# A change to a kernel

A Trainium2 kernel in Tile for eight cores. Each change is traced through the code before it is run; then its result is given, and at the end why.

## The inputs

From the reference program:

~~~python
kernel_name = 'mk_prb_d1_jaxref_r4_92c536'
~~~

The reference program's inputs, by name, type and shape, before any split over the cores:

~~~text
L0_attn_x: bfloat16 [4, 1024, 256]
L0_attn_W_qkv: bfloat16 [256, 768]
L0_attn_b_qkv: bfloat16 [768]
L0_attn_W_out: bfloat16 [256, 256]
L0_attn_b_out: bfloat16 [256]
L0_ffn_w_gate: bfloat16 [16, 256]
L0_ffn_w1_e: bfloat16 [16, 128, 256]
L0_ffn_w3_e: bfloat16 [16, 128, 256]
L0_ffn_w2_e: bfloat16 [16, 256, 128]
L0_ffn_w1_s: bfloat16 [256, 256]
L0_ffn_w3_s: bfloat16 [256, 256]
L0_ffn_w2_s: bfloat16 [256, 256]
~~~

## The kernel

This version passes the check below. Lines that stand in the diff are not repeated here, as marked.

~~~python
# ... lines 1 to 3 stand in the diff
import concourse.tile as tile
from concourse import mybir
AF = mybir.ActivationFunctionType
# ... lines 7 to 39 stand in the diff
    cb_np, cf_np, tb_np = _tables()
    cb_d = nc.inline_tensor(cb_np, name="cbt")
    cf_d = nc.inline_tensor(cf_np, name="cft")
    tb_d = nc.inline_tensor(tb_np, name="ropet")
    x2 = ins["L0_attn_x"][0]
    wqkv, bqkv = ins["L0_attn_W_qkv"], ins["L0_attn_b_qkv"]
    wout, bout = ins["L0_attn_W_out"], ins["L0_attn_b_out"]
    wg = ins["L0_ffn_w_gate"]
# ... lines 48 to 101 stand in the diff
        for q in range(4):
            nc.sync.dma_start_transpose(out=w1T[:, :, q * 512 : (q + 1) * 512], in_=w1f[q * 512 : (q + 1) * 512, :])
            nc.sync.dma_start_transpose(out=w3T[:, :, q * 512 : (q + 1) * 512], in_=w3f[q * 512 : (q + 1) * 512, :])
            nc.sync.dma_start_transpose(
# ... lines 106 to 141 stand in the diff
                if k == 0:
# ... lines 143 to 318 stand in the diff
                        for q in range(2):
                            nc.tensor.matmul(
# ... lines 321 to 330 stand in the diff
                    nc.vector.tensor_tensor(
                        out=on[:, q, g * 64 : (g + 1) * 64].rearrange("p (j d) -> p j d", d=16), in0=pv[:, :, q, 0:16],
# ... lines 333 to 340 stand in the diff
                nc.vector.tensor_copy(out=oT[:], in_=pt2[:])
                for k in range(2):
                    nc.tensor.matmul(y[:, q, :], lhsT=oT[:, k, :], rhs=wo[:, k, :], start=False, stop=(k == 1), skip_group_check=True)
            nc.vector.tensor_tensor(out=mine[c][:], in0=y[:], in1=xres[:, 2 * c : 2 * c + 2, :], op=OP.add)
            with tc.collective(replica_groups=[list(range(8))], shared_outs=[every[c][:]], sems=1) as cc:
                (recv,) = cc.sems
                inc = cc.remote_dma_broadcast_einops(every[c][:], mine[c][:].rearrange("p q f -> p (q f)"), remote_sem=recv, repeat="R p f -> S p R f")
                cc.wait_inc(recv, inc, acquire=[every[c][:]])
            ov = out[:, :, :].rearrange("b t f -> (b t) f").rearrange("(r c q p) f -> c p r q f", r=8, c=2, q=2)
            for q in range(2):
                nc.sync.dma_start(out=ov[c][:, :, q, :], in_=every[c][:, :, q * 256 : (q + 1) * 256])
~~~

## The check

Each version is built for the chip and then run in the instruction-level simulator with its race detector on. The run must end, and the outputs must be finite and agree with the reference within bounds. A version can fail by a data race, a semaphore race, a deadlock, NaN or inf, wrong values, a read of memory that it has not written, or a refusal by the build. The simulator fills memory that was never written with NaN and refuses most reads of bytes that still belong to an earlier tile. Tile gives a tile its slot at its first write; tiles of one tag take their slots in the order in which the code first writes them, while other ready work may be reordered; a deadlock over slots is found when the kernel is built.

## Change 1, to the kernel above

~~~diff
--- before.py
+++ after.py
@@ -1,3 +1,4 @@
+import contextlib
 import numpy as np
 import ml_dtypes
 import concourse.bass as bass
@@ -7,33 +8,41 @@
 OP = mybir.AluOpType
 BF = mybir.dt.bfloat16
 F32 = mybir.dt.float32
+I32 = mybir.dt.int32
 AX = mybir.AxisListType
-C0 = 60.0
+ET = mybir.EngineType
+C0 = 54.0
+BMAX = 128.0
+MMAX = 10.0
 def input_shard_spec():
     return {"L0_attn_x": (("core_a", "core_b"), None, None)}
+NCB = 128 + 4 * 128 + 8 + 16
 def _tables():
     bf = ml_dtypes.bfloat16
-    cb = np.zeros((128, 128 + 128 + 4), np.float32)
+    cb = np.zeros((128, NCB), np.float32)
     cb[:, :128] = np.eye(128)
-    for j in range(4):
-        for r in range(16):
-            cb[32 * j + r, 128 + 32 * j + r] = 1.0
-            cb[32 * j + 16 + r, 128 + 32 * j + r] = 1.0
-            cb[32 * j + r, 256 + j] = 1.0
+    for gg in range(2):
+        for j in range(4):
+            for r in range(16):
+                src = 16 * (4 * gg + j)
+                cb[src + r, 128 + gg * 256 + 32 * j + r] = 1.0
+                rot, sg = (r + 8, -1.0) if r < 8 else (r - 8, 1.0)
+                cb[src + rot, 128 + gg * 256 + 128 + 32 * j + r] = sg
+                cb[src + r, 640 + 4 * gg + j] = 1.0
+                cb[32 * j + r, 648 + gg * 8 + 4 * gg + j] = 1.0
     cf = np.zeros((128, 16), np.float32)
     for v in range(4):
         cf[32 * v : 32 * v + 32, v] = 1.0
         cf[32 * v + 16, 4] = -4.0 * C0
         cf[32 * v + 16, 5] = 1.0
+        cf[32 * v : 32 * v + 32, 6 + v] = -1.0
     inv = 1.0 / 10000.0 ** (np.arange(0, 16, 2, dtype=np.float64) / 16)
-    pos = np.arange(1536) % 1024
-    ang = pos[None, :] * inv[:, None]
+    ang = np.arange(1024)[None, :] * inv[:, None]
     cos, sin = np.cos(ang), np.sin(ang)
-    tb = np.zeros((128, 1536), np.float32)
-    for j in range(4):
-        for r in range(16):
-            tb[32 * j + r] = cos[r % 8]
-            tb[32 * j + 16 + r] = (-1.0 if r < 8 else 1.0) * sin[r % 8]
+    tb = np.zeros((128, 2, 1024), np.float32)
+    for p in range(128):
+        tb[p, 0] = cos[p % 8]
+        tb[p, 1] = sin[p % 8]
     return cb.astype(bf), cf, tb.astype(bf)
 def kernel(tc: tile.TileContext, ins: dict, outs: list) -> None:
     nc = tc.nc
@@ -48,54 +57,54 @@
     w1e, w3e, w2e = ins["L0_ffn_w1_e"], ins["L0_ffn_w3_e"], ins["L0_ffn_w2_e"]
     w1s, w3s, w2s = ins["L0_ffn_w1_s"], ins["L0_ffn_w3_s"], ins["L0_ffn_w2_s"]
     out = outs[0]
-    pid = nc.partition_id()
-    own = (pid % 2) * 512
-    oth = 512 - own
-    import contextlib
     with contextlib.ExitStack() as es:
         cp = es.enter_context(tc.sbuf_pool(name="const", bufs=1))
         wk = es.enter_context(tc.sbuf_pool(name="work", bufs=3))
         pp = es.enter_context(tc.psum_pool(name="ps", bufs=2))
         dp = es.enter_context(tc.tile_pool(name="dram", bufs=1, space=bass.MemoryType.DRAM))
-        def ps(shape, dtype, tag, bufs, name):
-            return pp.tile(shape, dtype, tag=tag, bufs=bufs, name=name)
+        BUFS = {"s": 2, "g": 1, "u": 1, "pv": 1, "y": 1}
+        def ps(shape, dtype, tag, name):
+            return pp.tile(shape, dtype, tag=tag, bufs=BUFS[tag], name=name)
         xt = cp.tile([128, 8, 256], BF, name="xt")
-        nc.sync.dma_start(out=xt[:, 0:4, :], in_=x2[bass.ds(own, 512), :].rearrange("(t p) c -> p t c", p=128))
-        nc.sync.dma_start(out=xt[:, 4:8, :], in_=x2[bass.ds(oth, 512), :].rearrange("(t p) c -> p t c", p=128))
+        for b in range(2):
+            nc.scalar.dma_start(out=xt[:, 4 * b : 4 * b + 4, :], in_=x2[b * 512 : (b + 1) * 512, :].rearrange("(t p) c -> p t c", p=128))
+        cb = cp.tile([128, NCB], BF, name="cb")
+        nc.sync.dma_start(out=cb[:], in_=cb_d[:, :])
+        brow = cp.tile([6, 128], BF, name="brow")
+        nc.sync.dma_start(out=brow[:], in_=bqkv[:].rearrange("(o n) -> o n", n=128))
+        cf = cp.tile([128, 16], F32, name="cf")
+        nc.sync.dma_start(out=cf[:], in_=cf_d[:, :])
         wn = cp.tile([128, 2, 768], BF, name="wn")
         nc.scalar.dma_start(out=wn[:], in_=wqkv[:, :].rearrange("(k p) n -> p k n", p=128))
-        cb = cp.tile([128, 260], BF, name="cb")
-        nc.scalar.dma_start(out=cb[:], in_=cb_d[:, :])
-        cf = cp.tile([128, 16], F32, name="cf")
-        nc.scalar.dma_start(out=cf[:], in_=cf_d[:, :])
-        tb = cp.tile([128, 1024], BF, name="tb")
-        nc.gpsimd.dma_start(out=tb[:], in_=tb_d[:, bass.ds(own, 1024)])
-        brow = cp.tile([1, 32, 32], BF, name="brow")
-        bsrc = bqkv[0:512].rearrange("(o h d) -> o h d", o=1, d=16)
-        nc.gpsimd.dma_start(out=brow[:, :, 0:16], in_=bsrc)
-        nc.gpsimd.dma_start(out=brow[:, :, 16:24], in_=bsrc[:, :, 8:16])
-        nc.gpsimd.dma_start(out=brow[:, :, 24:32], in_=bsrc[:, :, 0:8])
-        bvr = cp.tile([1, 512], BF, name="bvr")
-        nc.gpsimd.dma_start(out=bvr[:, 0:256], in_=bqkv[512:768].rearrange("(o n) -> o n", o=1))
-        nc.gpsimd.dma_start(out=bvr[:, 256:512], in_=bout[:].rearrange("(o n) -> o n", o=1))
+        tb = cp.tile([128, 2, 1024], BF, name="tb")
+        nc.scalar.dma_start(out=tb[:], in_=tb_d[:, :, :])
+        bor = cp.tile([1, 256], BF, name="bor")
+        nc.gpsimd.dma_start(out=bor[:], in_=bout[:].rearrange("(o n) -> o n", o=1))
         wo = cp.tile([128, 2, 256], BF, name="wo")
         nc.gpsimd.dma_start(out=wo[:], in_=wout[:, :].rearrange("(k p) n -> p k n", p=128))
+        pid = nc.partition_id()
+        half = pid % 2
+        own = half * 512
         ident = cb[:, 0:128]
-        sigma = cb[:, 128:256]
-        bm = cb[:, 256:260]
+        bm8 = cb[:, 640:648]
+        def sel(gg, s):
+            return cb[:, 128 + gg * 256 + s * 128 : 256 + gg * 256 + s * 128]
         ones = cp.tile([128, 128], BF, name="ones")
         nc.vector.memset(ones[:], 1.0)
+        epst = cp.tile([128, 1], F32, name="epst")
+        nc.vector.memset(epst[:], 1e-5)
+        warm = cp.tile([128, 1], F32, name="warm")
+        nc.scalar.activation(out=warm[:], in_=epst[:], func=AF.Sqrt)
         w1T = cp.tile([128, 2, 18 * 128], BF, name="w1T")
         w3T = cp.tile([128, 2, 18 * 128], BF, name="w3T")
         w2T = cp.tile([128, 18, 256], BF, name="w2T")
         wgT = cp.tile([128, 2, 16], BF, name="wgT")
         xrT = cp.tile([128, 2, 512], BF, name="xrT")
+        nc.sync.dma_start_transpose(out=xrT[:], in_=x2[bass.ds(own, 512), :])
+        nc.sync.dma_start_transpose(out=wgT[:], in_=wg[:, :])
         nc.sync.dma_start_transpose(out=w1T[:, :, 2048:2304], in_=w1s[:, :])
         nc.sync.dma_start_transpose(out=w3T[:, :, 2048:2304], in_=w3s[:, :])
         nc.sync.dma_start_transpose(out=w2T[:, 16:18, :], in_=w2s[:, :])
-        nc.sync.dma_start_transpose(out=wgT[:], in_=wg[:, :])
-        for i in range(4):
-            nc.sync.dma_start_transpose(out=xrT[:, :, i * 128 : (i + 1) * 128], in_=xt[:, i, :])
         w1f = w1e[:, :, :].rearrange("e f h -> (e f) h")
         w3f = w3e[:, :, :].rearrange("e f h -> (e f) h")
         w2f = w2e[:, :, :].rearrange("e h f -> (e h) f")
@@ -106,36 +115,29 @@
                 out=w2T[:, q * 4 : (q + 1) * 4, :].rearrange("p e h -> p (e h)").rearrange("p (o n) -> p o n", o=1),
                 in_=w2f[q * 1024 : (q + 1) * 1024, :],
             )
-        wqk = cp.tile([128, 2, 32, 32], BF, name="wqk")
-        wsrc = wn[:, :, 0:512].rearrange("p k (h d) -> p k h d", d=16)
-        for k in range(2):
-            nc.scalar.copy(out=wqk[:, k, :, 0:16], in_=wsrc[:, k])
-            nc.gpsimd.tensor_copy(out=wqk[:, k, :, 16:24], in_=wsrc[:, k, :, 8:16])
-            nc.gpsimd.tensor_copy(out=wqk[:, k, :, 24:32], in_=wsrc[:, k, :, 0:8])
-        wqkf = wqk[:].rearrange("p k h d -> p k (h d)")
+        pb = ps([128, 8], BF, "y", "pb")
+        nc.tensor.transpose(pb[:, 0:6], brow[:], ident[0:6, 0:6])
+        bcol = cp.tile([128, 8], F32, name="bcol")
+        nc.vector.tensor_copy(out=bcol[:, 0:6], in_=pb[:, 0:6])
         mv = cp.tile([128, 8, 2], F32, name="mv")
         rstd = cp.tile([128, 8], F32, name="rstd")
-        nmean = cp.tile([128, 8], F32, name="nmean")
-        epst = cp.tile([128, 1], F32, name="epst")
-        nc.vector.memset(epst[:], 1e-5)
         xn = cp.tile([128, 8, 256], BF, name="xn")
         xnT = cp.tile([128, 2, 1024], BF, name="xnT")
         for b in range(2):
+            sl = slice(4 * b, 4 * b + 4)
             for i in range(4 * b, 4 * b + 4):
                 st = wk.tile([128, 6], F32, name="st")
                 nc.vector.bn_stats(out=st[:], in_=xt[:, i, :])
                 nc.vector.bn_aggr(out=mv[:, i, :], in_=st[:])
-            sl = slice(4 * b, 4 * b + 4)
             nc.scalar.activation(out=rstd[:, sl], in_=mv[:, sl, 1], func=AF.Sqrt, bias=epst[:])
             nc.vector.reciprocal(out=rstd[:, sl], in_=rstd[:, sl])
-            nc.vector.tensor_scalar_mul(out=nmean[:, sl], in0=mv[:, sl, 0], scalar1=-1.0)
             for i in range(4 * b, 4 * b + 4):
                 nc.vector.tensor_scalar(
                     out=xn[:, i, :], in0=xt[:, i, :], scalar1=mv[:, i, 0:1], scalar2=rstd[:, i : i + 1],
                     op0=OP.subtract, op1=OP.mult,
                 )
             for k in range(2):
-                pt = ps([128, 512], BF, "gu", 2, "pt")
+                pt = ps([128, 512], BF, "g" if k == 0 else "u", "pt")
                 for i in range(4):
                     nc.tensor.transpose(pt[:, i * 128 : (i + 1) * 128], xn[:, 4 * b + i, k * 128 : (k + 1) * 128], ident)
                 dst = xnT[:, k, b * 512 : (b + 1) * 512]
@@ -143,176 +145,262 @@
                     nc.vector.tensor_copy(out=dst, in_=pt[:])
                 else:
                     nc.scalar.copy(out=dst, in_=pt[:])
-        pb = ps([128, 512], F32, "pv", 1, "pb")
-        browf = brow[:].rearrange("o h d -> o (h d)")
-        for g in range(8):
-            nc.tensor.matmul(pb[:, g : g + 1], lhsT=browf[:, g * 128 : (g + 1) * 128], rhs=ones[0:1, 0:1], start=True, stop=True)
-        bcol = cp.tile([128, 8], F32, name="bcol")
-        nc.vector.tensor_copy(out=bcol[:], in_=pb[:, 0:8])
+        xoT = cp.tile([128, 2, 512], BF, name="xoT")
+        nc.vector.tensor_copy(out=xoT[:], in_=xnT[:, :, bass.ds(own, 512)])
+        tq = cp.tile([128, 2, 512], BF, name="tq")
+        nc.gpsimd.dma_start(out=tq[:], in_=tb_d[:, :, bass.ds(own, 512)])
+        xo = cp.tile([128, 4, 256], BF, name="xo")
+        nc.gpsimd.dma_start(out=xo[:], in_=x2[bass.ds(own, 512), :].rearrange("(t p) c -> p t c", p=128))
+        mo = cp.tile([128, 4, 2], F32, name="mo")
+        nc.vector.tensor_copy(out=mo[:], in_=mv[:, bass.ds(half * 4, 4), :])
+        ro = cp.tile([128, 4], F32, name="ro")
+        nc.vector.tensor_copy(out=ro[:], in_=rstd[:, bass.ds(half * 4, 4)])
         Qz = cp.tile([128, 4, 4, 512], BF, name="Qz")
         Kf = cp.tile([128, 4, 1024], BF, name="Kf")
-        for g in range(4):
-            pq = ps([128, 2, 512], F32, "s", 2, "pq")
+        def prep(hg):
+            pk = ps([128, 2, 512], F32, "s", "pk")
+            kb = wk.tile([128, 1024], BF, name="kb", bufs=2)
+            for hf in range(2):
+                for k in range(2):
+                    nc.tensor.matmul(pk[:, hf, :], lhsT=wn[:, k, 256 + hg * 128 : 384 + hg * 128], rhs=xnT[:, k, hf * 512 : (hf + 1) * 512], start=(k == 0), stop=(k == 1))
+                nc.scalar.activation(out=kb[:, hf * 512 : (hf + 1) * 512], in_=pk[:, hf, :], func=AF.Identity, bias=bcol[:, 2 + hg : 3 + hg])
+            kr = wk.tile([128, 2, 1024], BF, name="kr", bufs=2)
+            for hf in range(2):
+                hs = slice(hf * 512, (hf + 1) * 512)
+                nc.vector.tensor_tensor(out=kr[:, :, hs], in0=kb[:, hs].unsqueeze(1).to_broadcast([128, 2, 512]), in1=tb[:, :, hs], op=OP.mult)
+            pq = ps([128, 512], F32, "g", "pq")
             for k in range(2):
-                nc.tensor.matmul(pq[:, 0, :], lhsT=wqkf[:, k, g * 128 : (g + 1) * 128], rhs=xnT[:, k, 0:512], start=(k == 0), stop=(k == 1))
-            qt_ = wk.tile([128, 512], BF, name="qt_")
-            nc.vector.scalar_tensor_tensor(out=qt_[:], in0=pq[:, 0, :], scalar=bcol[:, g : g + 1], in1=tb[:, 0:512], op0=OP.add, op1=OP.mult)
-            nc.tensor.matmul(pq[:, 1, :], lhsT=sigma, rhs=qt_[:], start=True, stop=True)
-            for j in range(4):
-                nc.vector.tensor_scalar(out=Qz[:, g, j, :], in0=pq[:, 1, :], scalar1=cf[:, 4:5], scalar2=cf[:, j : j + 1], op0=OP.add, op1=OP.mult)
-            pk = ps([128, 2, 512], F32, "s", 2, "pk")
-            kt_ = wk.tile([128, 1024], BF, name="kt_")
-            ks = wk.tile([128, 2], F32, name="ks")
-            for hf in range(2):
-                for k in range(2):
-                    nc.tensor.matmul(pk[:, hf, :], lhsT=wqkf[:, k, 512 + g * 128 : 512 + (g + 1) * 128], rhs=xnT[:, k, hf * 512 : (hf + 1) * 512], start=(k == 0), stop=(k == 1))
-                nc.vector.scalar_tensor_tensor(
-                    out=kt_[:, hf * 512 : (hf + 1) * 512], in0=pk[:, hf, :], scalar=bcol[:, 4 + g : 5 + g], in1=tb[:, hf * 512 : (hf + 1) * 512],
-                    op0=OP.add, op1=OP.mult, accum_out=ks[:, hf : hf + 1],
-                )
-            ksb = wk.tile([128, 2], BF, name="ksb")
-            nc.vector.tensor_copy(out=ksb[:], in_=ks[:])
-            pm = ps([128, 512], F32, "pv", 1, "pm")
-            for hf in range(2):
-                nc.tensor.matmul(pm[:, 0:1], lhsT=sigma, rhs=ksb[:, hf : hf + 1], start=(hf == 0), stop=(hf == 1))
-            mvec = wk.tile([128, 1], F32, name="mvec")
-            nc.vector.scalar_tensor_tensor(out=mvec[:], in0=pm[:, 0:1], scalar=-1.0 / 1024.0, in1=cf[:, 5:6], op0=OP.mult, op1=OP.add)
-            pk2 = ps([128, 2, 512], F32, "s", 2, "pk2")
-            for hf in range(2):
-                nc.tensor.matmul(pk2[:, hf, :], lhsT=sigma, rhs=kt_[:, hf * 512 : (hf + 1) * 512], start=True, stop=True)
-            nc.scalar.activation(out=Kf[:, g, :], in_=pk2[:].rearrange("p a b -> p (a b)"), func=AF.Identity, bias=mvec[:])
+                nc.tensor.matmul(pq[:], lhsT=wn[:, k, hg * 128 : (hg + 1) * 128], rhs=xoT[:, k, :], start=(k == 0), stop=(k == 1))
+            qb = wk.tile([128, 512], BF, name="qb", bufs=2)
+            nc.scalar.activation(out=qb[:], in_=pq[:], func=AF.Identity, bias=bcol[:, hg : hg + 1])
+            qr = wk.tile([128, 2, 512], BF, name="qr", bufs=2)
+            nc.vector.tensor_tensor(out=qr[:], in0=qb[:].unsqueeze(1).to_broadcast([128, 2, 512]), in1=tq[:], op=OP.mult)
+            sq = wk.tile([128, 1536], BF, name="sq", bufs=1)
+            nc.gpsimd.tensor_tensor(out=sq[:, 512:1536], in0=kb[:], in1=kb[:], op=OP.mult)
+            nc.gpsimd.tensor_tensor(out=sq[:, 0:512], in0=qb[:], in1=qb[:], op=OP.mult)
+            ksum = wk.tile([128, 2], F32, name="ksum", bufs=2)
+            for gg in range(2):
+                g = 2 * hg + gg
+                pk2 = ps([128, 2, 512], F32, "s", "pk2")
+                for hf in range(2):
+                    hs = slice(hf * 512, (hf + 1) * 512)
+                    for s in range(2):
+                        nc.tensor.matmul(pk2[:, hf, :], lhsT=sel(gg, s), rhs=kr[:, s, hs], start=(s == 0), stop=(s == 1))
+                nc.scalar.activation(out=Kf[:, g, :], in_=pk2[:].rearrange("p a b -> p (a b)"), func=AF.Identity, bias=cf[:, 5:6], accum_out=ksum[:, gg : gg + 1])
+                pq2 = ps([128, 512], F32, "u", "pq2")
+                for s in range(2):
+                    nc.tensor.matmul(pq2[:], lhsT=sel(gg, s), rhs=qr[:, s, :], start=(s == 0), stop=(s == 1))
+                Qf = wk.tile([128, 512], BF, name="Qf", bufs=2)
+                nc.vector.tensor_scalar(out=Qf[:], in0=pq2[:], scalar1=cf[:, 4:5], scalar2=None, op0=OP.add)
+                for j in range(4):
+                    eng = nc.gpsimd if (j == 3 or hg == 1) else nc.vector
+                    eng.tensor_scalar(out=Qz[:, g, j, :], in0=Qf[:], scalar1=cf[:, j : j + 1], scalar2=None, op0=OP.mult)
+            pn = ps([128, 512], F32, "y", "pn")
+            for i in range(12):
+                nc.tensor.matmul(pn[:, i * 8 : (i + 1) * 8], lhsT=sq[:, i * 128 : (i + 1) * 128], rhs=bm8, start=True, stop=True)
+            mx = wk.tile([128, 2, 8], BF, name="mx", bufs=1)
+            nc.vector.tensor_reduce(out=mx[:, 0, :], in_=pn[:, 0:32].rearrange("p (t h) -> p h t", h=8), axis=AX.X, op=OP.max)
+            nc.vector.tensor_reduce(out=mx[:, 1, :], in_=pn[:, 32:96].rearrange("p (t h) -> p h t", h=8), axis=AX.X, op=OP.max)
+            pnt = ps([8, 2, 128], BF, "y", "pnt")
+            for s in range(2):
+                nc.tensor.transpose(pnt[:, s, :], mx[:, s, :], ident)
+            mq = wk.tile([8, 4], F32, name="mq", bufs=1)
+            nc.vector.tensor_reduce(out=mq[:, 0:2], in_=pnt[:], axis=AX.X, op=OP.max)
+            ks2 = wk.tile([128, 2], BF, name="ks2", bufs=1)
+            kss = wk.tile([128, 2], F32, name="kss", bufs=1)
+            nc.vector.tensor_scalar(out=kss[:], in0=ksum[:], scalar1=BMAX / MMAX / 1024.0, scalar2=None, op0=OP.mult)
+            nc.vector.tensor_tensor(out=ks2[:], in0=kss[:], in1=kss[:], op=OP.mult)
+            pkb = ps([8, 8], F32, "y", "pkb")
+            for gg in range(2):
+                nc.tensor.matmul(pkb[:, 0:1], lhsT=cb[:, 648 + gg * 8 : 656 + gg * 8], rhs=ks2[:, gg : gg + 1], start=(gg == 0), stop=(gg == 1))
+            nc.vector.tensor_tensor(out=mq[:, 2:3], in0=mq[:, 1:2], in1=pkb[:, 0:1], op=OP.max)
+            nc.vector.tensor_tensor(out=mq[:, 3:4], in0=mq[:, 0:1], in1=mq[:, 2:3], op=OP.mult)
+            fl = wk.tile([8, 1], BF, name="fl", bufs=1)
+            nc.vector.tensor_scalar(out=fl[:], in0=mq[:, 3:4], scalar1=(4.0 * BMAX) ** 2, scalar2=None, op0=OP.is_lt)
+            pf = ps([1, 8], F32, "y", "pf")
+            nc.tensor.matmul(pf[:, 0:1], lhsT=fl[:], rhs=ones[0:8, 0:1], start=True, stop=True)
+            fi = cp.tile([1, 1], I32, name=f"fi{hg}")
+            nc.vector.tensor_copy(out=fi[:], in_=pf[:, 0:1])
+            good = nc.values_load(fi[0:1, 0:1], engines=[ET.PE, ET.DVE, ET.Pool, ET.Activation, ET.SP], min_val=0, max_val=8)
+            with tc.If(good < 8, preferred_fallthrough_block=False):
+                true_max(hg)
+        def true_max(hg):
+            idf = wk.tile([128, 128], F32, name="idf", bufs=1)
+            nc.gpsimd.tensor_copy(out=idf[:], in_=ident)
+            for gg in range(2):
+                g = 2 * hg + gg
+                M = wk.tile([128, 4, 128], F32, name="M", bufs=1)
+                nc.gpsimd.memset(M[:], 0.0)
+                for j in range(4):
+                    for qt in range(4):
+                        sp = ps([128, 2, 512], F32, "s", "sp")
+                        for hf in range(2):
+                            nc.tensor.matmul(sp[:, hf, :], lhsT=Qz[:, g, j, qt * 128 : (qt + 1) * 128], rhs=Kf[:, g, hf * 512 : (hf + 1) * 512], start=True, stop=True)
+                        nc.vector.tensor_reduce(out=M[:, qt, 32 * j + 16 : 32 * j + 17], in_=sp[:].rearrange("p a b -> p (a b)"), axis=AX.X, op=OP.max)
+                MT = ps([128, 512], F32, "g", "MT")
+                for qt in range(4):
+                    nc.tensor.transpose(MT[:, qt * 128 : (qt + 1) * 128], M[:, qt, :], idf[:])
+                for j in range(4):
+                    nc.vector.scalar_tensor_tensor(out=Qz[:, g, j, :], in0=MT[:], scalar=cf[:, 6 + j : 7 + j], in1=Qz[:, g, j, :], op0=OP.mult, op1=OP.add)
+        cbc = [cp.tile([128, 16, 256], BF, name=f"cbc{c}") for c in range(2)]
+        def gate():
+            pg = ps([128, 128], F32, "u", "pg")
+            for i in range(4):
+                for k in range(2):
+                    nc.tensor.matmul(pg[:, i * 16 : (i + 1) * 16], lhsT=xrT[:, k, i * 128 : (i + 1) * 128], rhs=wgT[:, k, :], start=(k == 0), stop=(k == 1))
+            for k in range(2):
+                nc.tensor.matmul(pg[:, 64:80], lhsT=ones[:], rhs=wgT[:, k, :], start=(k == 0), stop=(k == 1))
+            V, G = nc.vector, nc.gpsimd
+            pgs = cp.tile([128, 5, 16], F32, name="pgs")
+            V.tensor_copy(out=pgs[:], in_=pg[:, 0:80].rearrange("p (t e) -> p t e", e=16))
+            lg = cp.tile([128, 4, 16], F32, name="lg")
+            G.tensor_tensor(out=lg[:], in0=pgs[:, 4:5, :].to_broadcast([128, 4, 16]), in1=mo[:, :, 0:1].to_broadcast([128, 4, 16]), op=OP.mult)
+            G.tensor_tensor(out=lg[:], in0=pgs[:, 0:4, :], in1=lg[:], op=OP.subtract)
+            G.tensor_tensor(out=lg[:], in0=lg[:], in1=ro[:].unsqueeze(2).to_broadcast([128, 4, 16]), op=OP.mult)
+            nc.scalar.activation(out=lg[:], in_=lg[:], func=AF.Tanh, scale=0.5)
+            sc = cp.tile([128, 4, 4, 4], F32, name="sc")
+            scf = sc[:].rearrange("p t g e -> p (t g e)")
+            G.tensor_scalar(out=scf, in0=lg[:].rearrange("p t e -> p (t e)"), scalar1=0.5, scalar2=0.5, op0=OP.mult, op1=OP.add)
+            s2 = scf.rearrange("p (n a b) -> p n a b", a=2, b=2)
+            hi = cp.tile([128, 16, 2], F32, name="hi")
+            lo = cp.tile([128, 16, 2], F32, name="lo")
+            G.tensor_tensor(out=hi[:], in0=s2[:, :, :, 0], in1=s2[:, :, :, 1], op=OP.max)
+            G.tensor_tensor(out=lo[:], in0=s2[:, :, :, 0], in1=s2[:, :, :, 1], op=OP.min)
+            G.tensor_tensor(out=lo[:], in0=hi[:], in1=lo[:], op=OP.add)
+            gs = cp.tile([128, 4, 4], F32, name="gs")
+            gsf = gs[:].rearrange("p t g -> p (t g)")
+            gt1 = cp.tile([128, 16], F32, name="gt1")
+            G.tensor_tensor(out=gt1[:], in0=lo[:, :, 0], in1=lo[:, :, 1], op=OP.max)
+            G.tensor_tensor(out=gsf, in0=hi[:, :, 0], in1=hi[:, :, 1], op=OP.add)
+            G.tensor_tensor(out=gsf, in0=gsf, in1=gt1[:], op=OP.max)
+            rk = cp.tile([128, 4, 4], F32, name="rk")
+            cmp_ = cp.tile([128, 4, 4], F32, name="cmp_")
+            G.memset(rk[:], 0.0)
+            for a in range(4):
+                ga = gs[:, :, a : a + 1]
+                if a > 0:
+                    G.tensor_tensor(out=cmp_[:, :, 0:a], in0=ga.to_broadcast([128, 4, a]), in1=gs[:, :, 0:a], op=OP.is_gt)
+                if a < 3:
+                    G.tensor_tensor(out=cmp_[:, :, a + 1 : 4], in0=ga.to_broadcast([128, 4, 3 - a]), in1=gs[:, :, a + 1 : 4], op=OP.is_ge)
+                G.memset(cmp_[:, :, a : a + 1], 0.0)
+                G.tensor_tensor(out=rk[:], in0=rk[:], in1=cmp_[:], op=OP.add)
+            al = cp.tile([128, 4, 4], F32, name="al")
+            G.tensor_scalar(out=al[:], in0=rk[:], scalar1=1.5, scalar2=None, op0=OP.is_lt)
+            mk = cp.tile([128, 4, 16], F32, name="mk")
+            mk4 = mk[:].rearrange("p t (g e) -> p t g e", e=4)
+            sp1 = cp.tile([128, 4, 4, 4], F32, name="sp1")
+            G.tensor_scalar(out=sp1[:].rearrange("p t g e -> p (t g e)"), in0=scf, scalar1=1.0, scalar2=None, op0=OP.add)
+            G.tensor_tensor(out=mk4, in0=sp1[:], in1=al[:].unsqueeze(3).to_broadcast([128, 4, 4, 4]), op=OP.mult)
+            m8 = cp.tile([128, 4, 8], F32, name="m8")
+            rep = cp.tile([128, 4, 16], F32, name="rep")
+            for i in range(4):
+                V.max(out=m8[:, i, :], in_=mk[:, i, :])
+            V.memset(m8[:, :, 4:8], 0.0)
+            for i in range(4):
+                V.match_replace(out=rep[:, i, :], in_to_replace=m8[:, i, :], in_values=mk[:, i, :], imm_value=-2.0)
+            cw = cp.tile([128, 4, 16], F32, name="cw")
+            V.scalar_tensor_tensor(out=cw[:], in0=rep[:], scalar=-2.0, in1=sc[:].rearrange("p t g e -> p t (g e)"), op0=OP.is_equal, op1=OP.mult)
+            cw4 = cw[:].rearrange("p t (g e) -> p t g e", e=4)
+            V.tensor_tensor(out=cw4, in0=cw4, in1=al[:].unsqueeze(3).to_broadcast([128, 4, 4, 4]), op=OP.mult)
+            ws = cp.tile([128, 4], F32, name="ws")
+            V.tensor_reduce(out=ws[:], in_=cw[:], axis=AX.X, op=OP.add)
+            V.tensor_scalar(out=ws[:], in0=ws[:], scalar1=1e-6, scalar2=2.0, op0=OP.add, op1=OP.mult)
+            V.reciprocal(out=ws[:], in_=ws[:])
+            cwb = cp.tile([128, 4, 16], BF, name="cwb")
+            V.tensor_tensor(out=cwb[:], in0=cw[:], in1=ws[:].unsqueeze(2).to_broadcast([128, 4, 16]), op=OP.mult)
+            pc = ps([16, 512], BF, "u", "pc")
+            for i in range(4):
+                nc.tensor.transpose(pc[:, i * 128 : (i + 1) * 128], cwb[:, i, :], ident)
+            cT = cp.tile([16, 512], BF, name="cT")
+            V.tensor_copy(out=cT[:], in_=pc[:])
+            for c in range(2):
+                cd = dp.tile([16, 256], BF, name=f"cd{c}")
+                nc.sync.dma_start(out=cd[:], in_=cT[:, c * 256 : (c + 1) * 256])
+                for h in range(2):
+                    nc.sync.dma_start(
+                        out=cbc[c][:, 8 * h : 8 * h + 8, :].rearrange("p e t -> p (e t)"),
+                        in_=cd[8 * h : 8 * h + 8, :].rearrange("e t -> (e t)").rearrange("(o n) -> o n", o=1).to_broadcast([128, 2048]),
+                    )
         Va = cp.tile([128, 8, 16, 17], BF, name="Va")
         nc.gpsimd.memset(Va[:, :, :, 16:17], 1.0)
-        for i in range(8):
-            pv_ = ps([128, 256], F32, "gu", 2, "pv_")
+        def vproj():
+            for i in range(8):
+                pv_ = ps([128, 256], F32, ("pv", "g")[i % 2], "pv_")
+                for k in range(2):
+                    nc.tensor.matmul(pv_[:], lhsT=xnT[:, k, i * 128 : (i + 1) * 128], rhs=wn[:, k, 512:768], start=(k == 0), stop=(k == 1))
+                dst = Va[:, i, :, 0:16]
+                src = pv_[:].rearrange("p (h d) -> p h d", d=16)
+                if i % 2:
+                    nc.vector.tensor_copy(out=dst, in_=src)
+                else:
+                    nc.scalar.copy(out=dst, in_=src)
+        xres = cp.tile([128, 4, 256], F32, name="xres")
+        def residual():
+            bvT = cp.tile([128, 2, 128], BF, name="bvT")
             for k in range(2):
-                nc.tensor.matmul(pv_[:], lhsT=xnT[:, k, i * 128 : (i + 1) * 128], rhs=wn[:, k, 512:768], start=(k == 0), stop=(k == 1))
-            dst = Va[:, i, :, 0:16]
-            src = pv_[:].rearrange("p (h d) -> p h d", d=16)
-            if i % 2:
-                nc.vector.tensor_copy(out=dst, in_=src)
-            else:
-                nc.scalar.copy(out=dst, in_=src)
-        pbv = ps([128, 2, 128], F32, "gu", 2, "pbv")
-        for k in range(2):
-            nc.tensor.matmul(pbv[:, k, :], lhsT=bvr[0:1, k * 128 : (k + 1) * 128], rhs=ones[0:1, :], start=True, stop=True)
-        bvT = cp.tile([128, 2, 128], BF, name="bvT")
-        nc.vector.tensor_copy(out=bvT[:], in_=pbv[:])
-        pbo = ps([128, 256], F32, "gu", 2, "pbo")
-        for k in range(2):
-            nc.tensor.matmul(pbo[:], lhsT=bvT[:, k, :], rhs=wo[:, k, :], start=(k == 0), stop=False)
-        nc.tensor.matmul(pbo[:], lhsT=ones[0:1, :], rhs=bvr[0:1, 256:512], start=False, stop=True)
-        brd = cp.tile([128, 256], F32, name="brd")
-        nc.vector.tensor_copy(out=brd[:], in_=pbo[:])
-        xres = cp.tile([128, 4, 256], F32, name="xres")
-        for i in range(4):
-            nc.gpsimd.tensor_tensor(out=xres[:, i, :], in0=xt[:, i, :], in1=brd[:], op=OP.add)
-        pg = ps([128, 128], F32, "gu", 2, "pg")
-        for i in range(4):
+                nc.vector.tensor_scalar(out=bvT[:, k, :], in0=ones[:], scalar1=bcol[:, 4 + k : 5 + k], scalar2=None, op0=OP.mult)
+            pbo = ps([128, 256], F32, "u", "pbo")
             for k in range(2):
-                nc.tensor.matmul(pg[:, i * 16 : (i + 1) * 16], lhsT=xrT[:, k, i * 128 : (i + 1) * 128], rhs=wgT[:, k, :], start=(k == 0), stop=(k == 1))
-        for k in range(2):
-            nc.tensor.matmul(pg[:, 64:80], lhsT=ones[:], rhs=wgT[:, k, :], start=(k == 0), stop=(k == 1))
-        cs = cp.tile([128, 16], F32, name="cs")
-        nc.vector.tensor_copy(out=cs[:], in_=pg[:, 64:80])
-        lg = cp.tile([128, 4, 16], F32, name="lg")
-        hr = cp.tile([128, 4], F32, name="hr")
-        nc.vector.tensor_scalar_mul(out=hr[:], in0=rstd[:, 0:4], scalar1=0.5)
-        for i in range(4):
-            nc.vector.scalar_tensor_tensor(out=lg[:, i, :], in0=cs[:], scalar=nmean[:, i : i + 1], in1=pg[:, i * 16 : (i + 1) * 16], op0=OP.mult, op1=OP.add)
-            nc.scalar.activation(out=lg[:, i, :], in_=lg[:, i, :], func=AF.Tanh, scale=hr[:, i : i + 1])
-        sc = cp.tile([128, 4, 4, 4], F32, name="sc")
-        scf = sc[:].rearrange("p t g e -> p (t g e)")
-        nc.vector.tensor_scalar(out=scf, in0=lg[:].rearrange("p t e -> p (t e)"), scalar1=0.5, scalar2=0.5, op0=OP.mult, op1=OP.add)
-        s2 = scf.rearrange("p (n a b) -> p n a b", a=2, b=2)
-        hi = cp.tile([128, 16, 2], F32, name="hi")
-        lo = cp.tile([128, 16, 2], F32, name="lo")
-        nc.vector.tensor_tensor(out=hi[:], in0=s2[:, :, :, 0], in1=s2[:, :, :, 1], op=OP.max)
-        nc.vector.tensor_tensor(out=lo[:], in0=s2[:, :, :, 0], in1=s2[:, :, :, 1], op=OP.min)
-        nc.vector.tensor_tensor(out=lo[:], in0=hi[:], in1=lo[:], op=OP.add)
-        gs = cp.tile([128, 4, 4], F32, name="gs")
-        gsf = gs[:].rearrange("p t g -> p (t g)")
-        gt1 = cp.tile([128, 16], F32, name="gt1")
-        nc.vector.tensor_tensor(out=gt1[:], in0=lo[:, :, 0], in1=lo[:, :, 1], op=OP.max)
-        nc.vector.tensor_tensor(out=gsf, in0=hi[:, :, 0], in1=hi[:, :, 1], op=OP.add)
-        nc.vector.tensor_tensor(out=gsf, in0=gsf, in1=gt1[:], op=OP.max)
-        rk = cp.tile([128, 4, 4], F32, name="rk")
-        cmp_ = cp.tile([128, 4, 4], F32, name="cmp_")
-        nc.vector.memset(rk[:], 0.0)
-        for a in range(4):
-            ga = gs[:, :, a : a + 1]
-            if a > 0:
-                nc.vector.tensor_tensor(out=cmp_[:, :, 0:a], in0=ga.to_broadcast([128, 4, a]), in1=gs[:, :, 0:a], op=OP.is_gt)
-                nc.vector.tensor_tensor(out=rk[:, :, 0:a], in0=rk[:, :, 0:a], in1=cmp_[:, :, 0:a], op=OP.add)
-            if a < 3:
-                nc.vector.tensor_tensor(out=cmp_[:, :, a + 1 : 4], in0=ga.to_broadcast([128, 4, 3 - a]), in1=gs[:, :, a + 1 : 4], op=OP.is_ge)
-                nc.vector.tensor_tensor(out=rk[:, :, a + 1 : 4], in0=rk[:, :, a + 1 : 4], in1=cmp_[:, :, a + 1 : 4], op=OP.add)
-        al = cp.tile([128, 4, 4], F32, name="al")
-        nc.vector.tensor_scalar(out=al[:], in0=rk[:], scalar1=1.5, scalar2=None, op0=OP.is_lt)
-        mk = cp.tile([128, 4, 16], F32, name="mk")
-        mk4 = mk[:].rearrange("p t (g e) -> p t g e", e=4)
-        for i in range(4):
-            nc.vector.scalar_tensor_tensor(out=mk4[:, i], in0=sc[:, i], scalar=1.0, in1=al[:, i, :].unsqueeze(2).to_broadcast([128, 4, 4]), op0=OP.add, op1=OP.mult)
-        m8 = cp.tile([128, 4, 8], F32, name="m8")
-        rep = cp.tile([128, 4, 16], F32, name="rep")
-        for i in range(4):
-            nc.vector.max(out=m8[:, i, :], in_=mk[:, i, :])
-        nc.vector.memset(m8[:, :, 4:8], 0.0)
-        for i in range(4):
-            nc.vector.match_replace(out=rep[:, i, :], in_to_replace=m8[:, i, :], in_values=mk[:, i, :], imm_value=-2.0)
-        cw = cp.tile([128, 4, 16], F32, name="cw")
-        nc.vector.scalar_tensor_tensor(out=cw[:], in0=rep[:], scalar=-2.0, in1=sc[:].rearrange("p t g e -> p t (g e)"), op0=OP.is_equal, op1=OP.mult)
-        cw4 = cw[:].rearrange("p t (g e) -> p t g e", e=4)
-        nc.vector.tensor_tensor(out=cw4, in0=cw4, in1=al[:].unsqueeze(3).to_broadcast([128, 4, 4, 4]), op=OP.mult)
-        ws = cp.tile([128, 4], F32, name="ws")
-        nc.vector.tensor_reduce(out=ws[:], in_=cw[:], axis=AX.X, op=OP.add)
-        nc.vector.tensor_scalar(out=ws[:], in0=ws[:], scalar1=1e-6, scalar2=2.0, op0=OP.add, op1=OP.mult)
-        nc.vector.reciprocal(out=ws[:], in_=ws[:])
-        cwb = cp.tile([128, 4, 16], BF, name="cwb")
-        nc.vector.tensor_tensor(out=cwb[:], in0=cw[:], in1=ws[:].unsqueeze(2).to_broadcast([128, 4, 16]), op=OP.mult)
-        pc = ps([16, 512], BF, "gu", 2, "pc")
-        for i in range(4):
-            nc.tensor.transpose(pc[:, i * 128 : (i + 1) * 128], cwb[:, i, :], ident)
-        cT = cp.tile([16, 512], BF, name="cT")
-        nc.vector.tensor_copy(out=cT[:], in_=pc[:])
-        cd = dp.tile([16, 512], BF, name="cd")
-        nc.scalar.dma_start(out=cd[:], in_=cT[:])
-        cbc = cp.tile([128, 16, 512], BF, name="cbc")
-        nc.scalar.dma_start(out=cbc[:].rearrange("p e t -> p (e t)"), in_=cd[:].rearrange("e t -> (e t)").rearrange("(o n) -> o n", o=1).to_broadcast([128, 8192]))
+                nc.tensor.matmul(pbo[:], lhsT=bvT[:, k, :], rhs=wo[:, k, :], start=(k == 0), stop=False)
+            nc.tensor.matmul(pbo[:], lhsT=ones[0:1, :], rhs=bor[0:1, :], start=False, stop=True)
+            brd = cp.tile([128, 256], F32, name="brd")
+            nc.vector.tensor_copy(out=brd[:], in_=pbo[:])
+            for i in range(4):
+                nc.gpsimd.tensor_tensor(out=xres[:, i, :], in0=xo[:, i, :], in1=brd[:], op=OP.add)
+        prep(0)
+        vproj()
+        gate()
         mine = [cp.tile([128, 2, 256], BF, name=f"mine{c}") for c in range(2)]
         every = [cp.tile([128, 8, 512], BF, name=f"every{c}") for c in range(2)]
-        def ffn(c, e, y, first):
-            gu = ps([128, 2, 256], F32, "gu", 2, "gu")
+        def ffn(c, pr, y, first):
+            gp = ps([128, 2, 256], F32, "g", "gp")
+            up = ps([128, 2, 256], F32, "u", "up")
             ts = slice(c * 256, (c + 1) * 256)
-            for k in range(2):
-                nc.tensor.matmul(gu[:, 0, :], lhsT=w1T[:, k, e * 128 : (e + 1) * 128], rhs=xnT[:, k, ts], start=(k == 0), stop=(k == 1))
-            for k in range(2):
-                nc.tensor.matmul(gu[:, 1, :], lhsT=w3T[:, k, e * 128 : (e + 1) * 128], rhs=xnT[:, k, ts], start=(k == 0), stop=(k == 1))
-            t = wk.tile([128, 256], BF, name="t")
-            nc.scalar.activation(out=t[:], in_=gu[:, 0, :], func=AF.Tanh, scale=0.5)
-            a = wk.tile([128, 256], BF, name="a")
-            nc.vector.scalar_tensor_tensor(out=a[:], in0=t[:], scalar=1.0, in1=gu[:, 0, :], op0=OP.add, op1=OP.mult)
-            h = wk.tile([128, 256], BF, name="h")
-            if e >= 16:
-                nc.vector.scalar_tensor_tensor(out=h[:], in0=a[:], scalar=0.5, in1=gu[:, 1, :], op0=OP.mult, op1=OP.mult)
+            for a in range(2):
+                e = 2 * pr + a
+                for k in range(2):
+                    nc.tensor.matmul(gp[:, a, :], lhsT=w1T[:, k, e * 128 : (e + 1) * 128], rhs=xoT[:, k, ts], start=(k == 0), stop=(k == 1))
+            for a in range(2):
+                e = 2 * pr + a
+                for k in range(2):
+                    nc.tensor.matmul(up[:, a, :], lhsT=w3T[:, k, e * 128 : (e + 1) * 128], rhs=xoT[:, k, ts], start=(k == 0), stop=(k == 1))
+            t = wk.tile([128, 2, 256], BF, name="t")
+            nc.scalar.activation(out=t[:], in_=gp[:], func=AF.Tanh, scale=0.5)
+            av = wk.tile([128, 2, 256], BF, name="av")
+            nc.vector.scalar_tensor_tensor(out=av[:], in0=t[:], scalar=1.0, in1=gp[:], op0=OP.add, op1=OP.mult)
+            h = wk.tile([128, 2, 256], BF, name="h")
+            if pr == 8:
+                nc.vector.scalar_tensor_tensor(out=h[:], in0=av[:], scalar=0.5, in1=up[:], op0=OP.mult, op1=OP.mult)
             else:
-                b = wk.tile([128, 256], BF, name="b")
-                nc.vector.tensor_tensor(out=b[:], in0=a[:], in1=gu[:, 1, :], op=OP.mult)
-                nc.gpsimd.tensor_tensor(out=h[:], in0=b[:], in1=cbc[:, e, ts], op=OP.mult)
-            for q in range(2):
-                nc.tensor.matmul(y[:, q, :], lhsT=h[:, q * 128 : (q + 1) * 128], rhs=w2T[:, e, :], start=(first and q == 0), stop=False, skip_group_check=True)
+                b = wk.tile([128, 2, 256], BF, name="b")
+                nc.vector.tensor_tensor(out=b[:], in0=av[:], in1=up[:], op=OP.mult)
+                nc.gpsimd.tensor_tensor(out=h[:], in0=b[:], in1=cbc[c][:, 2 * pr : 2 * pr + 2, :], op=OP.mult)
+            def fin():
+                for a in range(2):
+                    for q in range(2):
+                        nc.tensor.matmul(
+                            y[:, q, :], lhsT=h[:, a, q * 128 : (q + 1) * 128], rhs=w2T[:, 2 * pr + a, :],
+                            start=(first and a == 0 and q == 0), stop=False, skip_group_check=True,
+                        )
+            return fin
+        y = None
         for c in range(2):
-            y = ps([128, 2, 256], F32, "y", 1, "y")
             on = wk.tile([128, 2, 256], BF, name="on")
-            order = [16, 17] + list(range(16))
-            pend = list(order)
+            pend = [8] + list(range(8))
+            slots = [8 + int(i * 23 / 9) for i in range(9)] if c == 0 else [2 + int(i * 27 / 9) for i in range(9)]
+            fins = []
             it = 0
             for g in range(4):
-                pv = ps([128, 4, 2, 17], F32, "pv", 1, "pv")
+                if c == 0 and g == 1:
+                    prep(1)
+                    residual()
+                if c == 0 and g == 0:
+                    pass
+                pv = ps([128, 4, 2, 17], F32, "pv", "pv")
                 for kt in range(8):
-                    s = ps([128, 4, 256], F32, "s", 2, "s")
-                    for j in range(4):
-                        nc.tensor.matmul(s[:, j, :], lhsT=Kf[:, g, kt * 128 : (kt + 1) * 128], rhs=Qz[:, g, j, c * 256 : (c + 1) * 256], start=True, stop=True)
+                    s = ps([128, 4, 256], F32, "s", "s")
+                    for jp in range(2):
+                        nc.tensor.matmul(s[:, 2 * jp : 2 * jp + 2, :], lhsT=Kf[:, g, kt * 128 : (kt + 1) * 128], rhs=Qz[:, g, 2 * jp : 2 * jp + 2, c * 256 : (c + 1) * 256], start=True, stop=True)
                     p = wk.tile([128, 4, 256], BF, name="p")
                     nc.scalar.activation(out=p[:], in_=s[:], func=AF.Exp, scale=0.25)
                     for j in range(4):
@@ -321,10 +409,14 @@
                                 pv[:, j, q, :], lhsT=p[:, j, q * 128 : (q + 1) * 128], rhs=Va[:, kt, 4 * g + j, :],
                                 start=(kt == 0 and j == 0 and q == 0), stop=(kt == 7), skip_group_check=True,
                             )
+                    if it in slots:
+                        if y is None or len(pend) == 9:
+                            y = ps([128, 2, 256], F32, "y", "y")
+                        if fins:
+                            fins.pop(0)()
+                        pr = pend.pop(0)
+                        fins.append(ffn(c, pr, y, pr == 8))
                     it += 1
-                    if pend and it * 18 >= (18 - len(pend)) * 28:
-                        e = pend.pop(0)
-                        ffn(c, e, y, e == 16)
                 rl = wk.tile([128, 4, 2], F32, name="rl")
                 nc.vector.reciprocal(out=rl[:], in_=pv[:, :, :, 16])
                 for q in range(2):
@@ -333,8 +425,10 @@
                         in1=rl[:, :, q : q + 1].to_broadcast([128, 4, 16]), op=OP.mult,
                     )
             assert not pend
+            for f in fins:
+                f()
             for q in range(2):
-                pt2 = ps([128, 2, 128], BF, "gu", 2, "pt2")
+                pt2 = ps([128, 2, 128], BF, "gu"[q], "pt2")
                 for k in range(2):
                     nc.tensor.transpose(pt2[:, k, :], on[:, q, k * 128 : (k + 1) * 128], ident)
                 oT = wk.tile([128, 2, 128], BF, name="oT")
~~~

### Trace

1. Hunks in order.
 - Tables: `cb` becomes [128, 664], `cf` gains columns 6–9, `tb` becomes [128, 2, 1024] at absolute positions.
 - Loads: x arrives in natural order, `brow` becomes [6, 128], `xrT` is transposed straight from DRAM at `bass.ds(own, 512)`.
 - PSUM tags become s, g, u, pv, y through `BUFS`.
 - New own-half copies are `xoT`, `tq`, `xo`, `mo`, `ro`.
 - Q/K work moves into `prep(hg)`, which ends in a norm test, `values_load` and `tc.If` around `true_max`.
 - `gate`, `vproj` and `residual` become functions; much of `gate` moves to GpSimd, and `cbc` splits in two.
 - `ffn` handles expert pairs and defers its w2 matmuls through `fin`. Score matmuls go two heads at a time. `pt2` takes tags `"gu"[q]`.

2. Tables. Does any index leave `cb`? NCB = 128+512+8+16 = 664. The largest columns are 128+256+128+96+15 = 623 for the selectors, 640+7 for `bm8`, and 648+8+4+3 = 663. All fit, and they do not overlap. For s=0 a selector moves row 16(4gg+j)+r to column 32j+r. For s=1 it takes row src+rot with sign −1 when r<8. The sine there is `sin[p % 8]`, and rot%8 equals r%8. So the result for r<8 is k[r]cos − k[r+8]sin, which is the sign rule of the removed table.

3. PSUM space. "s" is [128, 2, 512] F32, 4 KiB or two banks, with two slots: four banks. g, u, pv and y take one each, so eight in all. The Trainium skill's PSUM page gives 8 banks of 2 KiB per partition, so it fits exactly. Every other tile of the single tags is at most 2 KiB: `gp` is 2·256·4 = 2048 and `pn` is 512·4 = 2048.

4. Can "y" deadlock? In `prep` the tag serves pn, pnt, pkb, pf; pb precedes them. pn is read into `mx` before pnt is written, since the transposes read `mx`. pnt is read into `mq` before pkb, and pkb is read before `fl`, which pf needs. The accumulator is the danger, because `prep(1)` runs inside the attention loop at c=0, g=1. The slots for c=0 are 8+int(23i/9): 8, 10, 13, 15, 18, 20, 23, 25, 28. `it` is 8 at g=1, kt=0, after `prep(1)` has been issued, so no accumulator is open then. For c=1 the slots are 2, 5, …, 26; the new y is created at `len(pend) == 9`, and its first write is the first `fin` at it=5, after the add into `mine[0]` in the code. That slot frees.

5. Deferred `fin`. At slot n the list pops the fin of slot n−1, then appends its own, so one `h` is outstanding against three buffers. After g=3, `for f in fins: f()` drains the ninth. All slots lie below 32, so `assert not pend` holds. The first fin has pr=8, a=0, q=0 with start=True, which clears the bits of the whole bank; q=1 then overwrites on clear bits, and everything later accumulates. The closure binds `y` and `pr` as arguments, so the later rebinding does no harm.

6. Tags g and u. `gp` is read by Tanh and `av`, and `up` by `b` or `h`, none of which waits for the next pair. In `prep`, pq goes to `qb` and pq2 goes to `Qf`. `vproj` alternates pv and g, each evacuated at once. `pt2` takes g then u after the last pair. No cycle closes. In `gp`, the a=1 start clears bits of the a=0 group in the same bank. That group already has both k matmuls, so only bits go and no data is lost.

7. Are the own-half copies in the right order? `xoT` copies columns own..own+511 of `xnT`, after both b trips have written it. `mo` takes tiles half·4..+3 of `mv`. `tq` takes the same positions from DRAM. `xo` and `xrT` take the same rows. Keys and values keep natural order 0..1023, and `tb` covers that order, so the softmax sums cover the same set.
 The DRAM source of `dma_start_transpose` now has a register-held start. The Trainium skill does not say that a transpose refuses this. The [512, 256] to [128, 2, 512] form matches the q slices of `w1T`. It is a remaining build risk, with no printed line against it.

8. Biases. `brow` row n holds bqkv[128n..]; its transpose writes `pb[:, 0:6]`, an even count from an aligned start, as the PSUM page requires of 2-byte transposes. q uses 0+hg, k uses 2+hg, v uses 4+k. `bcol[:, 6:8]` is never written; is it read? The highest index is `5 + k` with k=1 as a slice end, thus 6. It is not.

9. Exponent offset. `Qf` row 32j+16 is −216, which bf16 holds exactly, and Kf row 32j+16 is 1 by `bias=cf[:, 5:6]`. The scaled score is qk/4 − 54. A head counts as good if |q|²·max(|k|², 163.84·|kmean|²) < 512². That bounds qk/4 by 128 and the mean logit by −10 from below. exp(74) is about 1e32 and 1024 of them stay under the fp32 limit; exp(−64) is about 1e−28, so the denominator is not zero. Otherwise `true_max` runs.

10. Norm path. sq columns 0:512 hold q and 512:1536 hold k, so twelve matmuls give pn columns 0:32 for q and 32:96 for k, as the reduces read. `mx` has both halves written. `pnt` is [8, 2, 128], fully written. `pkb[:, 0:1]` accumulates over gg into heads 4gg+j through the two 8-column blocks. `fl` is [8, 1], and pf sums it over eight partitions to at most 8, within `max_val=8`. `ksum` gets both columns through `accum_out`. Each DVE instruction here has at most one PSUM tensor input, the limit the PSUM page gives.

11. Conditional block. `true_max` reads Qz and Kf for g = 2hg and 2hg+1, both written earlier in that `prep`. `M` is memset before its single-column writes. MT is F32 from F32 with an F32 identity. Row 32j+16 carries the maximum, and `cf[:, 6 + j]` is −1 on that block only, so Qz gets −max in the row where Kf is 1. No tile made inside is read outside. "s" and "g" are free by then, since pk2 and pq have been evacuated.

12. GpSimd operands: does any sit in PSUM? `pgs` is copied out by VectorE first, and `sq`, `Qz`, `xres` and `h` read SBUF only. All pass. In `cmp_`, columns 0:a, a and a+1:4 are written before each full add; at a=0 the first range is skipped, but column 0 is memset and 1:4 compared. `m8` and `rep` keep their old form.

13. `cbc[c]`: each `cd` is written [16, 256], and two broadcasts of 8·256 = 2048 elements fill rows 0–7 and 8–15. The consumer `cbc[c][:, 2 * pr : 2 * pr + 2, :]` runs up to row 15 at pr=7. Shared pair 8 skips it. Its factor 0.5 is explicit, while the routed weights get it from `scalar2=2.0` before the reciprocal.

14. Attention matmul: rhs `[128, 2, 256]` is 512 columns into half of `s`, one bank each. `pv` is one group with a single start. Group g=1 uses Kf and Qz from `prep(0)`; g=2 and g=3 come from `prep(1)`, issued before g=1.

15. Space: the const tiles come to roughly 129 KiB and the work tiles to about 48 KiB per partition, below 208 KiB.

16. Forecast: no place traced leads to a failure. The riskiest new access is the y bank shared between `prep(1)` and the expert accumulator; the slot list starting at 8 closes it. Remaining doubt sits with the register-addressed transpose and the `tc.If`, whose builder code is not printed. A pass is expected.

Verdict before the run: it passes the check (chance of passing: 77 in 100).

### Result

The version was refused by the build.

~~~text
AssertionError: tensor_tensor on nc.gpsimd: max with in0 dt.float32, in1 dt.float32 and out dt.float32 has no Pool-engine datapath: with a floating-point out the Pool engine runs only pow, or add, subtract and mult on floating-point inputs (neuron-cc: NCC_IBIR766 "the Pool engine only supports pow/add/subtract/mult for float TensorTensor", or NCC_IXCG966 / NCC_IXCG083 when in0 is a 32- or 64-bit integer); use nc.vector.tensor_tensor
~~~

## Trying a fix

The message refuses a `tensor_tensor` on `nc.gpsimd` with op max and two dt.float32 inputs and a dt.float32 output. For a floating-point output a Pool `tensor_tensor` has only pow, or add, subtract and mult on floating-point inputs. In `gate`, `G` is `nc.gpsimd`; the change moved the routing there. The first max in code order is the write of `hi`, whose inputs are slices of the F32 tile `sc`. The same slip stands in five other lines: min into `lo`, max into `gt1`, max into `gsf`, and `is_gt` and `is_ge` into `cmp_`. Each needs an engine with that op, and the removed code ran all six on VectorE. The G lines that add, subtract or multiply satisfy the rule and stay. The `is_lt` into `al` is a `tensor_scalar`, which the message does not name.

~~~diff
--- before.py
+++ after.py
@@ -265,13 +265,13 @@
             hi = cp.tile([128, 16, 2], F32, name="hi")
             lo = cp.tile([128, 16, 2], F32, name="lo")
-            G.tensor_tensor(out=hi[:], in0=s2[:, :, :, 0], in1=s2[:, :, :, 1], op=OP.max)
-            G.tensor_tensor(out=lo[:], in0=s2[:, :, :, 0], in1=s2[:, :, :, 1], op=OP.min)
+            V.tensor_tensor(out=hi[:], in0=s2[:, :, :, 0], in1=s2[:, :, :, 1], op=OP.max)
+            V.tensor_tensor(out=lo[:], in0=s2[:, :, :, 0], in1=s2[:, :, :, 1], op=OP.min)
             G.tensor_tensor(out=lo[:], in0=hi[:], in1=lo[:], op=OP.add)
             gs = cp.tile([128, 4, 4], F32, name="gs")
             gsf = gs[:].rearrange("p t g -> p (t g)")
             gt1 = cp.tile([128, 16], F32, name="gt1")
-            G.tensor_tensor(out=gt1[:], in0=lo[:, :, 0], in1=lo[:, :, 1], op=OP.max)
+            V.tensor_tensor(out=gt1[:], in0=lo[:, :, 0], in1=lo[:, :, 1], op=OP.max)
             G.tensor_tensor(out=gsf, in0=hi[:, :, 0], in1=hi[:, :, 1], op=OP.add)
-            G.tensor_tensor(out=gsf, in0=gsf, in1=gt1[:], op=OP.max)
+            V.tensor_tensor(out=gsf, in0=gsf, in1=gt1[:], op=OP.max)
             rk = cp.tile([128, 4, 4], F32, name="rk")
             cmp_ = cp.tile([128, 4, 4], F32, name="cmp_")
@@ -280,7 +280,7 @@
                 ga = gs[:, :, a : a + 1]
                 if a > 0:
-                    G.tensor_tensor(out=cmp_[:, :, 0:a], in0=ga.to_broadcast([128, 4, a]), in1=gs[:, :, 0:a], op=OP.is_gt)
+                    V.tensor_tensor(out=cmp_[:, :, 0:a], in0=ga.to_broadcast([128, 4, a]), in1=gs[:, :, 0:a], op=OP.is_gt)
                 if a < 3:
-                    G.tensor_tensor(out=cmp_[:, :, a + 1 : 4], in0=ga.to_broadcast([128, 4, 3 - a]), in1=gs[:, :, a + 1 : 4], op=OP.is_ge)
+                    V.tensor_tensor(out=cmp_[:, :, a + 1 : 4], in0=ga.to_broadcast([128, 4, 3 - a]), in1=gs[:, :, a + 1 : 4], op=OP.is_ge)
                 G.memset(cmp_[:, :, a : a + 1], 0.0)
                 G.tensor_tensor(out=rk[:], in0=rk[:], in1=cmp_[:], op=OP.add)
~~~

No floating-point max, min or comparison `tensor_tensor` stays on Pool. Shapes, tiles and space are unchanged; Tile adds the waits where `hi`, `lo`, `gsf` and `cmp_` now pass between VectorE and GpSimd, and every operand is in SBUF from partition 0. The refusal came early in the build, so it may hide others: the Pool `is_lt`, the slot waits around `tc.If`, or a later numeric fault. A pass is more likely than not. Chance of passing: 70 in 100.

The patched version passed the check.

The pass confirms that the build accepts the kernel once the six lines run on VectorE, and that the `is_lt` into `al` may stay on Pool as a `tensor_scalar`; the patched version was not run on a chip. No run tested the five lines beside `hi` alone. "The refusal came early in the build" has no support: the message gives no stage. The patch cures the fault for the check and gives up the move to GpSimd for those six lines only.

## Why change 1 failed

The rule that decides the case comes from the message: it goes by the operation and the data types, whatever memory holds the operands. The kernel before the change issued the same operations on `nc.vector`, and that engine choice alone protected them.

On a chip. The build refuses this version, so no program exists and nothing reaches a chip.

The trace in hindsight. Step 12 is where the fault slipped by. It asked "GpSimd operands: does any sit in PSUM?" and answered "All pass". It tested the memory of the operands and never the operation against the engine.

Its list "`sq`, `Qz`, `xres` and `h`" leaves out most of the moved block of `gate`, although step 1 had noted that much of `gate` moves to GpSimd. It then traced `cmp_` for write order and passed over the compares themselves.

The diff shows the removed `nc.vector.tensor_tensor(out=hi[:], ...)` and the added `G.tensor_tensor(out=hi[:], ...)`: same operation, same F32 tiles, new engine. Sorting the Pool `tensor_tensor` calls by `op=` would have isolated max, min and the compares as the only kinds beyond add, subtract and mult.

Step 16 called the y bank the riskiest new access and left its remaining doubt on the register-addressed transpose and the `tc.If`. The refusal came from none of the three, and the patched version passed with all three unchanged.

To carry over. When a change moves elementwise instructions from VectorE to GpSimd, check each `op=` with its dtypes as well as where the operands live: by this message a floating-point-output Pool `tensor_tensor` runs only pow, or add, subtract and mult on floating-point inputs.
